# A change to a kernel

A Trainium2 kernel in raw Bass. Each change is traced through the code before it is run; then its result is given, and at the end why.

## The inputs

The reference program's inputs, by name, type and shape:

~~~text
x: float32 [16, 256, 512]
ctx_1024: float32 [16, 256, 512]
L0_attn_ln_gamma: float32 [512]
L0_attn_ln_beta: float32 [512]
L0_attn_Wq: float32 [512, 512]
L0_attn_bq: float32 [512]
L0_attn_Wk: float32 [512, 512]
L0_attn_bk: float32 [512]
L0_attn_Wv: float32 [512, 512]
L0_attn_bv: float32 [512]
L0_attn_Wo: float32 [512, 512]
L0_attn_bo: float32 [512]
L0_xattn_Wq: float32 [512, 1024]
L0_xattn_Wk: float32 [512, 1024]
L0_xattn_Wv: float32 [512, 1024]
L0_xattn_Wo: float32 [1024, 512]
L0_ffn_Wr: float32 [512, 8]
L0_ffn_W1: float32 [8, 512, 2048]
L0_ffn_b1: float32 [8, 2048]
L0_ffn_W2: float32 [8, 2048, 512]
L0_ffn_b2: float32 [8, 512]
~~~

## The kernel

This version passes the check below. Parts that the changes do not touch are left out, as marked.

~~~python
from contextlib import ExitStack
import concourse.bass as bass
from concourse import mybir
P = 128
F32 = mybir.dt.float32
F32R = mybir.dt.float32r
BF16 = mybir.dt.bfloat16
I32 = mybir.dt.int32
ALU = mybir.AluOpType
ACT = mybir.ActivationFunctionType
AX = mybir.AxisListType
EPS = 1e-5
MASKED = -1e30
B, L, D = 16, 256, 512
T = L // P
KT = D // P
HEADS = 16
# ... lines 18 to 20 left out
def fp(ap):
    return ap.bitcast(F32)
# ... lines 23 to 33 left out
def stand(eng, sem, value, stood):
    eng.wait_ge(sem, value)
    eng.sem_inc(stood, 1)
D1 = D // HEADS
# ... lines 38 to 57 left out
    return sum(n for n, by in map(spare_uses, steps) if by in released_by)
# ... lines 59 to 66 left out
        bank, before = self.n % 2, self.past[self.n]
# ... lines 68 to 71 left out
def self_attention(nc, x, gamma, beta, weights, biases, rope, x1, ahead):
    with ExitStack() as ctx:
        def sb(name, shape, dt=F32):
            return ctx.enter_context(nc.sbuf_tensor(name, shape, dt))
        def sem(name):
            return ctx.enter_context(nc.semaphore(name))
        def banks(name, n):
            return [ctx.enter_context(nc.psum_tensor(f"{name}{i}", [P, 512], F32)) for i in range(n)]
        halves = [[sb(f"a_w{e}{i}", [P, KT, D], F32R) for e in "hl"] for i in range(4)]
        wh, wl = [w[0] for w in halves], [w[1] for w in halves]
        bias = [sb(f"a_bias{i}", [P, D]) for i in range(4)]
        ident = sb("a_ident", [P, P])
        identb = sb("a_identb", [P, P], BF16)
        causal = sb("a_causal", [P, P], BF16)
        tables = sb("a_rope", [P, 2, 2, T, D1])
# ... lines 87 to 92 stand in the diff
            scaled = [sctx.enter_context(nc.sbuf_tensor(f"a_scaled{i}", [P, KT, D], F32)) for i in range(3)]
            gcol = sctx.enter_context(nc.sbuf_tensor("a_gcol", [P, KT], F32))
# ... lines 95 to 100 stand in the diff
            w_hi = sctx.enter_context(nc.semaphore("a_w_hi"))
            rep_ready = sctx.enter_context(nc.semaphore("a_rep_ready"))
            bw_ready = sctx.enter_context(nc.semaphore("a_bw_ready"))
            block = sctx.enter_context(nc.Block())
# ... lines 105 to 118 stand in the diff
                pool.memset(identb[:, :], 0.0).then_inc(made, 1)
                pool.memset(causal[:, :], 0.0).then_inc(made, 1)
                pool.memset(half[:, :], -0.5)
                pool.memset(acc[:, :, :], 0.0)
                pool.memset(o[:, :, :], 0.0)
                pool.wait_ge(made, 3)
                pool.affine_select(ident[:, :], ident[:, :], [[-1, P]], ALU.not_equal, 1.0, base=0, channel_multiplier=1)
                pool.affine_select(identb[:, :], identb[:, :], [[-1, P]], ALU.not_equal, 1.0, base=0, channel_multiplier=1)
# ... lines 127 to 148 stand in the diff
                    act.wait_ge(w_in[i], 16)
                    if i < 3:
                        act.wait_ge(w_scaled, i + 1)
                    act.activation(wh[i][:, :, :], (raw[i] if i == 3 else scaled[i])[:, :, :], ACT.Copy).then_inc(w_hi, 1)
            @block.tensor
            def _(pe):
                pe.wait_ge(rep_ready, 1)
                for i in range(3):
                    pe.wait_ge(w_in[i], 16)
                    bank = (F_ps[0], F_ps[1], S_ps[0])[i]
# ... lines 159 to 165 stand in the diff
        turned = [sb(f"a_turned{i}", [P, D]) for i in range(2)]
        stack = [[sb(f"a_stack{i}{t}", [P, HEADS, 4, D1], F32R) for t in range(T)] for i in range(2)]
        stackT = [sb(f"a_stackT{i}", [P, HEADS, L], F32R) for i in range(2)]
        v = [sb(f"a_v{t}", [P, HEADS, 2, D1], F32R) for t in range(T)]
        vfull = [sb(f"a_vfull{t}", [P, D]) for t in range(T)]
        negmax = sb("a_negmax", [P, 2, 4])
        probs = [sb(f"a_probs{i}", [P, 512]) for i in range(2)]
        sums = sb("a_sums", [P, T, HEADS])
        pTh = [sb(f"a_pTh{i}", [P, 4, P], F32R) for i in range(2)]
        pTl = [sb(f"a_pTl{i}", [P, 4, P], F32R) for i in range(2)]
        rsum = sb("a_rsum", [P, T, 4])
        osum = sb("a_osum", [P, T, 4, D1])
        oTh = [sb(f"a_oTh{t}", [P, KT, P], F32R) for t in range(T)]
        oTl = [sb(f"a_oTl{t}", [P, KT, P], F32R) for t in range(T)]
        bn = sb("a_bn", [P, 2, T, 6])
# ... lines 181 to 191 stand in the diff
                                for by in (("dve", "act"), ("dve",), ("act",))))
        def spare_first():
            return SpareBanks(0, 0, 0)
        def spare_last():
            return spare(B - 1, LAST1)
        def wait_spare(eng, before, first):
            by, count = before
            if not (first and isinstance(count, int) and count <= 0):
                eng.wait_ge(s["f_" + by], count)
# ... lines 201 to 208 stand in the diff
                sp.dma_start(x1[b + 1].rearrange("(t p) d -> p t d", p=P), acc[:, :, :]).then_inc(s["out_done"], 16)
            def load_acc(b):
# ... lines 211 to 217 stand in the diff
                store(b - 1)
                load_acc(b)
            load_xs(B - 1, spare(B - 2, to_nz).ready)
            for b in (B - 2, B - 1):
                store(b - 1)
                load_acc(b)
            sp.wait_ge(s["f_ready"], spare(B - 1).ready)
            for destination, source, arrived in ahead:
                sp.dma_start(destination, source).then_inc(arrived, 16)
            store(B - 1)
            sp.wait_ge(s["out_done"], 16 * (B + 1))
        @block.gpsimd
        def _(pool):
            pool.sem_inc(s["turned_ready"], 2)
            pool.sem_inc(s["base_ready"], 1)
            def rsqrt(own, which, ready):
                pool.tensor_scalar(ve[:, which, :], mv[:, which, :, 1], EPS, None, ALU.add).then_inc(s["own_pool"], 1)
                pool.wait_ge(s["own_pool"], own.next())
                pool.tensor_tensor(rstd[:, which, :], ve[:, which, :], half[:, :], ALU.pow).then_inc(ready, 1)
            def turn(own, by_dve, n, i):
# ... lines 238 to 242 left out
                pool.wait_ge(s["f_dve"], by_dve)
                pool.wait_ge(s["turned_ready"], n + 1)
                pool.tensor_tensor(turn_cos[:, :].rearrange("p (h d) -> p h d", h=HEADS),
                                   biased[i % 2][:, :].rearrange("p (h d) -> p h d", h=HEADS), cos, ALU.mult)
                for e in range(2):
                    last = pool.tensor_tensor(sn[:, :, :, e], b4[:, :, :, 1 - e],
                                              sin[:, :, e].unsqueeze(1).to_broadcast([P, HEADS, D1 // 2]), ALU.mult)
                last.then_inc(s["own_pool"], 1)
                pool.wait_ge(s["turned_lo"], n)
                pool.wait_ge(s["own_pool"], own.next())
                pool.tensor_tensor(turned[i % 2][:, :], turn_cos[:, :], turn_sin[:, :], ALU.add).then_inc(s["turned_ready"], 1)
            def body(b, order, ring, own):
                for step in order:
# ... lines 256 to 258 left out
                    if step[0] == "nstat":
                        stand(pool, s["stat"], b + step[1] + 1, s["stood"])
                        rsqrt(own, 0, s["rstd_ready"])
# ... lines 262 to 264 left out
                    elif step[0] == "pstat":
                        stand(pool, s["stat2"], b + 1, s["stood"])
                        rsqrt(own, 1, s["rstd2_ready"])
                    elif step[0] == "base":
                        pool.wait_ge(s["acc_in"], 16 * (b + 1))
                        pool.tensor_tensor(acc[:, :, :], acc[:, :, :], bias[3][:, :].unsqueeze(1).to_broadcast([P, T, D]),
                                           ALU.add).then_inc(s["base_ready"], 1)
# ... lines 272 to 278 left out
        def _(act):
            act.sem_inc(s["exp_done"], 2)
            def body(b, order, ring):
                u0 = NU1 * b
                for step in order:
                    n, by = spare_uses(step)
                    uses = [ring.next(by) for _ in range(n)]
                    if step[0] == "S":
                        u = step[1]
                        t, heads, g = UNITS1[u]
                        act.wait_ge(s["max_ready"], u0 + u + 1)
                        act.wait_ge(s["t_ready"], u0 + u + 1)
                        nj = P * (t + 1)
                        for j, h in enumerate(heads):
                            last = act.activation(probs[u % 2][:, j * nj:(j + 1) * nj], S_ps[u % 2][:, j * nj:(j + 1) * nj],
                                                  ACT.Exp, bias=negmax[:, u % 2, j:j + 1], accum_out=sums[:, t, h:h + 1])
                        last.then_inc(s["exp_done"], 1)
                    elif step[0] == "T":
                        u = step[1]
                        act.wait_ge(s["t_ready"], u0 + u + 3)
                        act.wait_ge(s["pv_done"], u0 + u + 1)
                        act.activation(pTh[u % 2][:, :, :], T_ps[u % 2][:, :], ACT.Copy).then_inc(s["p_hi"], 1)
                    elif step[0] == "nz":
                        for j, (bank, ready, _) in enumerate(uses):
                            act.wait_ge(s["f_ready"], ready)
                            act.activation(zh[:, 2 * j:2 * j + 2, :], F_ps[bank][:, :], ACT.Copy).then_inc(s["z_hi"], 1)
                    elif step[0] == "nstack":
                        i = step[1]
                        w, t = i % 2, i // 2
                        act.wait_ge(s["turned_ready"], 4 * (b + 1) + i + 3)
                        places = stack[w][t][:, :, 0:2, :] if w == 0 else stack[w][t][:, :, 0:4:2, :]
                        act.activation(places, turned[i % 2][:, :].rearrange("p (h d) -> p h d", h=HEADS).unsqueeze(2)
                                       .to_broadcast([P, HEADS, 2, D1]), ACT.Copy).then_inc(s["turned_hi"], 1)
                    elif step[0] == "nturn":
                        g, w = step[1:]
                        for t, (bank, ready, _) in enumerate(uses if w == 0 else []):
                            act.wait_ge(s["f_ready"], ready)
                            act.activation(stackT[w][:, 4 * g:4 * g + 4, t * P:(t + 1) * P], F_ps[bank][:, :]
                                           .rearrange("p (h q) -> p h q", h=4), ACT.Copy).then_inc(s["f_act"], 1)
                    elif step == ("nval", 0):
                        filled = ring.made["dve"]
                    elif step[0] in ("split", "nsplit"):
                        t = step[1]
                        act.wait_ge(s["pv_done"], NU1 * (b + (step[0] == "nsplit")) + 2)
                        act.wait_ge(s["f_dve"], filled if t == 0 else spare(b).made["dve"] - after(ORDER1, ("nval", 1)))
                        act.activation(v[t][:, :, 0, :], vfull[t][:, :].rearrange("p (h d) -> p h d", h=HEADS), ACT.Copy).then_inc(s["v_hi"], 1)
                    elif step[0] == "pot":
                        t = step[1]
                        bank, ready, _ = uses[0]
                        act.wait_ge(s["f_ready"], ready)
                        act.activation(oTh[t][:, :, :], F_ps[bank][:, :], ACT.Copy).then_inc(s["ot_hi"], 1)
# ... lines 330 to 335 left out
        def _(dve):
            dve.sem_inc(s["turned_lo"], 2)
            dve.sem_inc(s["v_lo"], 2)
            dve.sem_inc(s["p_lo"], 2)
            dve.sem_inc(s["o_ready"], 2)
            def own_step(own, last):
                last.then_inc(s["own_dve"], 1)
                stand(dve, s["own_dve"], own.next(), s["stood"])
            def outputs(b, g, own):
                dve.wait_ge(s["pv_done"], NU1 * b + 3 * g + 3 + 2)
                dve.wait_ge(s["o_ready"], 4 * b + g + 2)
# ... lines 347 to 349 left out
                dve.tensor_tensor(o[:, :, 4 * D1 * g:4 * D1 * (g + 1)].rearrange("p t (h d) -> p t h d", h=4), osum[:, :, :, :],
                                  rsum[:, :, :].unsqueeze(3).to_broadcast([P, T, 4, D1]), ALU.mult).then_inc(s["o_ready"], 1)
            def body(b, order, ring, own):
                u0 = NU1 * b
                for step in order:
# ... lines 355 to 366 left out
                        dve.tensor_tensor(pTl[u % 2][:, :, :], T_ps[u % 2][:, :].rearrange("p (a q) -> p a q", a=4), fp(pTh[u % 2][:, :, :]), ALU.subtract).then_inc(s["p_lo"], 1)
# ... lines 368 to 378 left out
                    elif step[0] in ("nnorm", "pnorm"):
                        which, rows, n, done = (0, xs, b + step[1] + 1, "z_ready") if step[0] == "nnorm" else (1, acc, b + 1, "out_ready")
# ... lines 381 to 395 left out
                        dve.tensor_tensor(biased[i % 2][:, :], F_ps[bank][:, :], bias[i % 2][:, :], ALU.add).then_inc(s["f_dve"], 1)
# ... lines 397 to 403 left out
                        dve.tensor_tensor(vfull[t][:, :], F_ps[bank][:, :], bias[2][:, :], ALU.add).then_inc(s["f_dve"], 1)
# ... lines 405 to 413 left out
                        dve.tensor_tensor(oTl[t][:, :, :], F_ps[bank][:, :].rearrange("p (a q) -> p a q", a=KT), fp(oTh[t][:, :, :]), ALU.subtract).then_inc(s["f_dve"], 1)
# ... lines 415 to 419 left out
                        dve.scalar_tensor_tensor(acc[:, t, :], acc[:, t, :], 2.0, F_ps[bank][:, :], ALU.mult, ALU.add).then_inc(s["f_dve"], 1)
# ... lines 421 to 434 left out
            def turned_lo(b, i):
# ... lines 436 to 447 left out
        def _(pe):
            pe.sem_inc(s["t_ready"], 2)
            pe.sem_inc(s["pv_done"], 2)
            def body(b, order, ring, first):
                u0 = NU1 * b
                split = {}
                for step in order:
                    n, by = spare_uses(step)
                    uses = [ring.next(by) for _ in range(n)]
                    if step[0] == "S":
# ... lines 458 to 460 left out
                        pe.wait_ge(s["exp_done"], u0 + u + 1)
                        if u == 0:
                            pe.wait_ge(s["f_act"], spare(b).made["act"])
                            pe.wait_ge(s["f_dve"], spare(b).made["dve"] - after(ORDER1, ("nturn", 3, 1)))
# ... lines 465 to 467 left out
                        pe.matmul(S_ps[u % 2][:, :].rearrange("p (h j) -> p h j", j=nj)[:, :, nj - P:nj], identb[:, :],
                                  causal[:, :].unsqueeze(1).to_broadcast([P, len(heads), P]), start=False, stop=True).then_inc(s["s_ready"], 1)
                    elif step[0] == "T":
                        u = step[1]
                        pe.wait_ge(s["exp_done"], u0 + u + 3)
                        pe.wait_ge(s["p_lo"], u0 + u + 1)
                        for a in range(4):
                            last = pe.transpose(T_ps[u % 2][:, a * P:(a + 1) * P], probs[u % 2][:, a * P:(a + 1) * P], ident[:, :])
                        last.then_inc(s["t_ready"], 1)
                    elif step[0] == "V":
                        u = step[1]
                        t, heads, g = UNITS1[u]
                        pe.wait_ge(s["p_lo"], u0 + u + 3)
                        if u < T:
                            pe.wait_ge(s["v_lo"], 2 * b + u + 1 + 2)
                        if u % 3 == 0:
                            pe.wait_ge(s["o_ready"], 4 * b + g + 1)
# ... lines 485 to 490 left out
                        last.then_inc(s["pv_done"], 1)
                    elif step[0] == "nz":
                        pe.wait_ge(s["z_ready"], b + 2)
                        for j, (bank, _, before) in enumerate(uses):
                            wait_spare(pe, before, first)
                            for a in range(2):
                                for t in range(T):
                                    k = 2 * j + a
                                    last = pe.transpose(F_ps[bank][:, a * L + t * P:a * L + (t + 1) * P],
                                                        xs[:, t, k * P:(k + 1) * P], ident[:, :])
                            last.then_inc(s["f_ready"], 1)
                    elif step[0] == "nproj" or step[0] == "nval":
# ... lines 503 to 506 left out
                        if step == ("nproj", 0):
                            pe.wait_ge(s["f_dve"], ring.made["dve"] - 1)
                        for k in range(KT):
                            last = product3(pe, F_ps[bank][:, :], (zh[:, k, t * P:(t + 1) * P], zl[:, k, t * P:(t + 1) * P]),
                                            (wh[w][:, k, :], wl[w][:, k, :]), k == 0, k == KT - 1)
                        last.then_inc(s["f_ready"], 1)
                    elif step[0] == "nturn":
                        g, w = step[1:]
                        if (g, w) == (0, 0):
                            pe.wait_ge(s["turned_lo"], 4 * (b + 2) + 2)
                        for t, (bank, _, before) in enumerate(uses):
                            wait_spare(pe, before, first)
                            for a in range(4):
                                last = pe.transpose(F_ps[bank][:, a * P:(a + 1) * P], fp(stack[w][t][:, 4 * g + a, :, :]), ident[:, :])
                            last.then_inc(s["f_ready"], 1)
                    elif step[0] == "pot":
# ... lines 523 to 526 left out
                        pe.wait_ge(s["o_ready"], 4 * b + 2)
                        for k in range(KT):
                            last = pe.transpose(F_ps[bank][:, k * P:(k + 1) * P], o[:, t, k * P:(k + 1) * P], ident[:, :])
                        last.then_inc(s["f_ready"], 1)
                    elif step[0] == "py":
# ... lines 532 to 534 left out
                        pe.wait_ge(s["f_dve"], split[t])
                        for k in range(KT):
                            last = product3(pe, F_ps[bank][:, :], (oTh[t][:, k, :], oTl[t][:, k, :]),
                                            (wh[3][:, k, :], wl[3][:, k, :]), k == 0, k == KT - 1)
                        last.then_inc(s["f_ready"], 1)
# ... lines 540 to 546 left out
PAIRS = HEADS // 2
WINDOW = 128
ORDER2 = []
for _m in range(PAIRS - 1):
# ... lines 551 to 561 left out
def cross_attention(nc, x1, context, weights, x2, x2T, pooled_out, raw, w_in):
    with ExitStack() as ctx:
        def sb(name, shape, dt=F32):
            return ctx.enter_context(nc.sbuf_tensor(name, shape, dt))
        def sem(name):
            return ctx.enter_context(nc.semaphore(name))
        def banks(name, n):
            return [ctx.enter_context(nc.psum_tensor(f"{name}{i}", [P, 512], F32)) for i in range(n)]
        xs = sb("c_xs", [P, 2, T, D])
# ... lines 571 to 575 left out
        rows = [KT, KT, KT, PAIRS]
        cols = [EMBED, EMBED, EMBED, D]
        wh = [sb(f"c_wh{i}", [P, rows[i], cols[i]], F32R) for i in range(4)]
        wl = [sb(f"c_wl{i}", [P, rows[i], cols[i]], F32R) for i in range(4)]
# ... lines 580 to 582 left out
        half = sb("c_half", [P, T])
        pooled = sb("c_pooled", [P, KT, B + 1])
        qh = [sb(f"c_qh{i}", [P, 2, L], F32R) for i in range(2)]
        ql = [sb(f"c_ql{i}", [P, 2, L], F32R) for i in range(2)]
        kh = [sb(f"c_kh{i}", [P, L], F32R) for i in range(2)]
        kl = [sb(f"c_kl{i}", [P, L], F32R) for i in range(2)]
        acc = sb("c_acc", [P, T, D])
# ... lines 590 to 605 stand in the diff
                    last = pool.memset(m[:, :], 0.0)
                last.then_inc(made, 1)
                pool.memset(half[:, :], -0.5)
                for m in (acc[:, :, :], mv[:, :, :], rstd[:, :]):
                    pool.memset(m, 0.0)
                for i in range(2):
                    pool.memset(fp(qh[i][:, :, :]), 0.0)
                    pool.memset(fp(ql[i][:, :, :]), 0.0)
                pool.wait_ge(made, 1)
                for m in (ident, identb):
# ... lines 616 to 632 stand in the diff
        pTl = [sb(f"c_pTl{i}", [P, 4, P], F32R) for i in range(2)]
        rsum = sb("c_rsum", [P, T, 2])
        o = sb("c_o", [P, T, 2, D2])
        oTh = [sb(f"c_oTh{i}", [P, L], F32R) for i in range(2)]
# ... lines 637 to 646 stand in the diff
        def turn_banks(b):
            return SpareBanks(24 * b, 24 * b + 2, 0)
        def turn_uses(kind):
# ... lines 650 to 668 stand in the diff
                sp.dma_start(acc[:, :, :], rows_of(x1, b + 1)).then_inc(s["acc_in"], 16)
            def store(b):
                sp.wait_ge(s["out_ready"], b + 2)
                sp.dma_start(rows_of(x2, b + 1), acc[:, :, :]).then_inc(s["out_done"], 16)
            def store_transposed(b):
# ... lines 674 to 680 stand in the diff
            batch(B - 1, False)
            store(B - 1)
            store_transposed(B)
            sp.wait_ge(s["s_dve"], 8 + 10 * (B - 1) + 4)
            sp.dma_start(pooled_out, pooled[:, :, :]).then_inc(s["pooled_done"], 16)
            sp.wait_ge(s["pooled_done"], 16)
            sp.wait_ge(s["out_done"], 16 * (B + 1))
            sp.wait_ge(s["outT_done"], 16 * (B + 2))
        @block.gpsimd
        def _(pool):
            pool.sem_inc(s["rstd_ready"], 1)
            with pool.Fori(0, B) as b:
                stand(pool, s["stat"], b + 1, s["stood"])
                pool.tensor_scalar(ve[:, :], mv[:, :, 1], EPS, None, ALU.add).then_inc(s["own_pool"], 1)
                pool.wait_ge(s["own_pool"], b + 1)
                pool.tensor_tensor(rstd[:, :], ve[:, :], half[:, :], ALU.pow).then_inc(s["rstd_ready"], 1)
        @block.scalar
        def _(act):
            act.sem_inc(s["exp_done"], 2)
            def body(b, order, ring, turns, first):
                for kind, i in order:
# ... lines 702 to 704 left out
                    if kind == "S":
                        act.wait_ge(s["max_ready"], 16 * b + i + 1)
                        for j in range(2):
                            last = act.activation(probs[i % 2][:, j, :], S_ps[uses[0][0]][:, j * L:(j + 1) * L], ACT.Exp,
                                                  bias=negmax[:, i % 2, j:j + 1], accum_out=sums[:, i % 2, i - i % 2 + j:i - i % 2 + j + 1])
                        last.then_inc(s["exp_done"], 1)
                    elif kind in ("T", "ot"):
                        bank, ready, _ = uses[0]
                        act.wait_ge(s["t_ready"], ready)
                        to, n = (pTh[i % 2][:, :, :], 512) if kind == "T" else (oTh[i % 2][:, :], L)
                        act.activation(to, T_ps[bank][:, 0:n], ACT.Copy).then_inc(s["t_hi"], 1)
                    elif kind in ("prj", "nprj"):
                        act.wait_ge(s["f_ready"], project_count(b, kind, i))
                        for j in range(2):
                            h = slice(j * D2, (j + 1) * D2)
                            act.activation(qh[i % 2][h, j, :], F_ps[h, 0:L], ACT.Copy, scale=D2 ** -0.5)
                        act.activation(kh[i % 2][:, :], F_ps[:, L:2 * L], ACT.Copy).then_inc(s["f_hi"], 1)
                    elif kind == "nx":
                        bank, ready, _ = uses[0]
                        act.wait_ge(s["s_ready"], ready)
                        act.activation(inTh[:, i // 2, 2 * (i % 2):2 * (i % 2) + 2, :], S_ps[bank][:, :], ACT.Copy).then_inc(s["n_hi"], 1)
                    elif kind == "nv":
                        bank, ready, _ = uses[0]
                        act.wait_ge(s["s_ready"], ready)
                        if not first:
                            act.wait_ge(s["pv_done"], PAIRS * (b + 1))
                        act.activation(v[i // 2][:, 8 * (i % 2):8 * (i % 2) + 8, 0, :], S_ps[bank][:, :]
                                       .rearrange("p (h d) -> p h d", h=8), ACT.Copy).then_inc(s["n_hi"], 1)
                    elif kind in ("xt", "lxt"):
                        bank, ready, _ = uses[0]
                        act.wait_ge(s["outT_done"], 16 * (b + (kind == "lxt") + 1))
                        act.wait_ge(s["s_ready"], ready)
                        act.activation(outT[:, 2 * i:2 * i + 2, :], S_ps[bank][:, :], ACT.Copy).then_inc(s["outT_ready"], 1)
# ... lines 738 to 742 left out
        def _(dve):
            dve.sem_inc(s["t_dve"], 2)
            dve.sem_inc(s["f_dve"], 1)
            dve.sem_inc(s["o_ready"], 1)
            dve.sem_inc(s["y_dve"], 1)
            def outputs(b, m, own):
                dve.wait_ge(s["pv_done"], PAIRS * b + m + 1)
                dve.wait_ge(s["o_ready"], PAIRS * b + m + 1)
                dve.reciprocal(rsum[:, :, :], sums[:, :, 2 * m:2 * m + 2])
                dve.tensor_reduce(o[:, :, :, :].rearrange("p t h d -> p (t h) d"), O_ps[:, :]
                                  .rearrange("p (g e d) -> p g d e", e=2, d=D2), AX.X, ALU.add).then_inc(s["own_dve"], 1)
                stand(dve, s["own_dve"], own.next(), s["stood"])
                dve.tensor_tensor(o[:, :, :, :], o[:, :, :, :], rsum[:, :, :].unsqueeze(3).to_broadcast([P, T, 2, D2]),
                                  ALU.mult).then_inc(s["o_ready"], 1)
            def body(b, order, ring, turns, own):
                for kind, i in order:
# ... lines 759 to 761 left out
                    if kind == "S":
                        bank, ready, _ = uses[0]
                        dve.wait_ge(s["s_ready"], ready)
                        dve.wait_ge(s["exp_done"], 16 * b + i + 1)
                        dve.tensor_reduce(negmax[:, i % 2, :], S_ps[bank][:, :].rearrange("p (h j) -> p h j", h=2),
                                          AX.X, ALU.max, negate=True).then_inc(s["max_ready"], 1)
                    elif kind in ("T", "ot"):
                        bank, ready, _ = uses[0]
                        dve.wait_ge(s["t_hi"], ready)
                        if kind == "T":
                            dve.tensor_tensor(pTl[i % 2][:, :, :], T_ps[bank][:, :].rearrange("p (a q) -> p a q", a=4),
                                              fp(pTh[i % 2][:, :, :]), ALU.subtract).then_inc(s["t_dve"], 1)
                        else:
                            dve.tensor_tensor(oTl[i % 2][:, :], T_ps[bank][:, 0:L], fp(oTh[i % 2][:, :]), ALU.subtract).then_inc(s["t_dve"], 1)
# ... lines 776 to 778 left out
                    elif kind in ("prj", "nprj"):
                        dve.wait_ge(s["f_hi"], project_count(b, kind, i))
                        for j in range(2):
                            h = slice(j * D2, (j + 1) * D2)
                            dve.scalar_tensor_tensor(ql[i % 2][h, j, :], F_ps[h, 0:L], D2 ** -0.5, fp(qh[i % 2][h, j, :]),
                                                     ALU.mult, ALU.subtract)
                        dve.tensor_tensor(kl[i % 2][:, :], F_ps[:, L:2 * L], fp(kh[i % 2][:, :]), ALU.subtract).then_inc(s["f_dve"], 1)
                    elif kind == "nx":
                        bank, _, _ = uses[0]
                        half_of = (slice(None), i // 2, slice(2 * (i % 2), 2 * (i % 2) + 2))
                        dve.wait_ge(s["n_hi"], 8 * (b + 1) + i + 1)
                        dve.tensor_tensor(inTl[half_of], S_ps[bank][:, :].rearrange("p (a q) -> p a q", a=2), fp(inTh[half_of]),
                                          ALU.subtract).then_inc(s["s_dve"], 1)
                    elif kind == "nv":
                        bank, _, _ = uses[0]
                        dve.wait_ge(s["n_hi"], 8 * (b + 1) + 4 + i + 1)
                        h = slice(8 * (i % 2), 8 * (i % 2) + 8)
                        dve.tensor_tensor(v[i // 2][:, h, 1, :], S_ps[bank][:, :].rearrange("p (h d) -> p h d", h=8),
                                          fp(v[i // 2][:, h, 0, :]), ALU.subtract).then_inc(s["s_dve"], 1)
                    elif kind in ("xt", "lxt"):
                        bank, _, _ = uses[0]
                        entry = b + (kind == "lxt")
                        dve.wait_ge(s["outT_ready"], 2 * entry + i + 1)
                        dve.tensor_reduce(pooled[:, 2 * i:2 * i + 2, entry], S_ps[bank][:, :].rearrange("p (a q) -> p a q", a=2),
                                          AX.X, ALU.add).then_inc(s["s_dve"], 1)
                    elif kind in ("norm", "lnorm"):
# ... lines 805 to 807 left out
                        last.then_inc(s["out_ready"], 1)
                    elif (kind, i) == ("y", PAIRS - 1):
                        dve.wait_ge(s["acc_in"], 16 * (b + 1))
                        dve.wait_ge(s["y_ready"], b + 1)
                        for t in range(T):
                            last = dve.tensor_tensor(acc[:, t, :], Y_ps[t][:, :], acc[:, t, :], ALU.add)
                        last.then_inc(s["y_dve"], 1)
                        dve.wait_ge(s["y_dve"], b + 2)
# ... lines 816 to 930 left out
FC = 4
FT = FF // P // FC
RING = 4
# ... lines 934 to 940 left out
def route(nc, pooled_in, wr, banks, table, etab, btab, newtab):
    with ExitStack() as ctx:
        def sb(name, shape, dt=F32):
            return ctx.enter_context(nc.sbuf_tensor("r_" + name, shape, dt))
# ... lines 945 to 1033 left out
def experts(nc, x2, x2T, pooled_in, wr, w1, b1, w2, b2, out):
    with ExitStack() as ctx:
        def sb(name, shape, dt=F32):
            return ctx.enter_context(nc.sbuf_tensor("e_" + name, shape, dt))
        def sem(name):
            return ctx.enter_context(nc.semaphore("e_" + name))
        def banks(name, n):
            return [ctx.enter_context(nc.psum_tensor(f"e_{name}{i}", [P, 512], F32)) for i in range(n)]
# ... lines 1042 to 1071 left out
        raw = [sb(f"raw{i}", [P, 4, 512]) for i in range(RING)]
        wh = {"w1": [sb(f"w1h{c}", [P, KT, 512], F32R) for c in range(FC)], "w2": [sb(f"w2h{c}", [P, FT, D], F32R) for c in range(FC)]}
        wl = {"w1": [sb(f"w1l{c}", [P, KT, 512], F32R) for c in range(FC)], "w2": [sb(f"w2l{c}", [P, FT, D], F32R) for c in range(FC)]}
# ... lines 1075 to 1089 left out
        w_in = [sem(f"w_in{i}") for i in range(RING)]
# ... lines 1091 to 1152 left out
                pool.sem_inc(s["stood"], 1)
# ... lines 1154 to 1164 left out
                pool.tensor_scalar(ve[:, :], mv[:, :, 1], EPS, None, ALU.add).then_inc(s["own_pool"], 1)
                pool.wait_ge(s["own_pool"], 2 * n + 1)
                pool.tensor_tensor(rstd[:, :], ve[:, :], half[:, :], ALU.pow).then_inc(s["own_pool"], 1)
# ... lines 1168 to 1183 left out
        def _(act):
# ... lines 1185 to 1190 left out
            def hidden(n, c):
                if c == 0:
                    act.wait_ge(s["b1_ready"], n + 1)
                for j in range(2):
# ... lines 1195 to 1197 left out
                    for a in range(2):
                        last = act.activation(hf[j][:, a, :], H_ps[2 * (c % 2) + j][:, a * L:(a + 1) * L], ACT.Gelu,
                                              bias=b1cur[:, FT * c + 2 * j + a:FT * c + 2 * j + a + 1])
# ... lines 1201 to 1207 left out
                act.sem_inc(s["w_hi"], 1)
# ... lines 1209 to 1215 left out
            def body(n, order, new):
                for kind, i in order:
# ... lines 1218 to 1228 left out
                    elif kind == "nx":
# ... lines 1230 to 1232 left out
                        act.activation(xh[:, :, :], xraw[:, :, :], ACT.Copy).then_inc(s["x_hi"], 1)
# ... lines 1234 to 1239 left out
        def _(dve):
            dve.sem_inc(s["w_lo"], RING)
            dve.sem_inc(s["x_lo"], 1)
            dve.sem_inc(s["h_lo"], 2)
            dve.sem_inc(s["base_ready"], 1)
            dve.sem_inc(s["y_read"], 1)
            def split(n, chunk):
                kind, c = chunk
                k = CHUNKS.index(chunk)
                dve.wait_ge(s["w_hi"], chunk_no(n, chunk) + 1)
                dve.tensor_tensor(wl[kind][c][:, :, :], raw[k % RING][:, :, :], fp(wh[kind][c][:, :, :]), ALU.subtract).then_inc(s["w_lo"], 1)
            def hidden(n, c):
                for j in range(2):
                    g = 2 * (FC * n + c) + j
                    dve.wait_ge(s["h_hi"], g + 1)
                    dve.tensor_tensor(hl[c % 2][:, 2 * j:2 * j + 2, :], hf[j][:, :, :], fp(hh[c % 2][:, 2 * j:2 * j + 2, :]),
                                      ALU.subtract).then_inc(s["h_lo"], 1)
            def in_place(n, chunk):
                dve.wait_ge(s["w_lo"], chunk_no(n, chunk) + RING)
                dve.sem_inc(s["w_lo"], 1)
# ... lines 1260 to 1264 left out
            def body(n, order, new):
                for kind, i in order:
# ... lines 1267 to 1274 left out
                    elif kind == "nx":
                        dve.wait_ge(s["x_hi"], n + 2)
                        dve.tensor_tensor(xl[:, :, :], xraw[:, :, :], fp(xh[:, :, :]), ALU.subtract).then_inc(s["x_lo"], 1)
                    elif kind == "base":
                        dve.wait_ge(s["acc_in"], 16 * (n + 1))
                        dve.wait_ge(s["b2_in"], 16 * (n + 1))
                        dve.wait_ge(s["weight_ready"], n + 1)
                        for t in range(T):
                            last = dve.scalar_tensor_tensor(acc[:, t, :], b2cur[:, :], wcur[:, 0:1], acc[:, t, :], ALU.mult, ALU.add)
                        last.then_inc(s["base_ready"], 1)
                    elif kind == "end":
                        dve.wait_ge(s["base_ready"], n + 2)
                        dve.wait_ge(s["y_done"], FC * (n + 1))
                        for t in range(T):
                            last = dve.scalar_tensor_tensor(acc[:, t, :], Y_ps[t][:, :], wcur[:, 0:1], acc[:, t, :], ALU.mult, ALU.add)
# ... lines 1290 to 1293 left out
                        last.then_inc(s["own_dve"], 1)
                        stand(dve, s["own_dve"], n + 1, s["stood"])
                        for t in range(T):
                            last = dve.bn_aggr(mv[:, t, :], bn[:, t, :])
                        last.then_inc(s["stat"], 1)
# ... lines 1299 to 1304 left out
        def _(pe):
            def hidden(n, c):
                pe.wait_ge(s["w_lo"], chunk_no(n, ("w1", c)) + RING + 1)
                if c == 0:
                    pe.wait_ge(s["x_lo"], n + 2)
                for j in range(2):
                    g = 2 * (FC * n + c) + j
                    pe.wait_ge(s["gelu_done"], g + 1)
                    for a in range(2):
                        f = slice((2 * j + a) * P, (2 * j + a + 1) * P)
                        for k in range(KT):
                            last = product3(pe, H_ps[2 * (c % 2) + j][:, a * L:(a + 1) * L], (wh["w1"][c][:, k, f], wl["w1"][c][:, k, f]),
                                            (xh[:, k, :], xl[:, k, :]), k == 0, k == KT - 1)
                    last.then_inc(s["h_ready"], 1)
            def result(n, c):
                pe.wait_ge(s["w_lo"], chunk_no(n, ("w2", c)) + RING + 1)
# ... lines 1321 to 1323 left out
                for a in range(FT):
                    for t in range(T):
                        q = slice(t * P, (t + 1) * P)
                        last = product3(pe, Y_ps[t][:, :], (hh[c % 2][:, a, q], hl[c % 2][:, a, q]), (wh["w2"][c][:, a, :], wl["w2"][c][:, a, :]),
# ... lines 1328 to 1351 left out
NAMES = (["x", "ctx_1024"] + ["L0_attn_" + n for n in ATTN] + ["L0_xattn_W" + c for c in "qkvo"]
         + ["L0_ffn_" + n for n in ("Wr", "W1", "b1", "W2", "b2")])
def decoder_layer(nc, a, out):
    x1 = nc.dram_tensor("x1", (B + 1, L, D), F32).ap()
    x2 = nc.dram_tensor("x2", (B + 1, L, D), F32).ap()
    x2T = nc.dram_tensor("x2T", (B + 1, P, KT, L), F32).ap()
    pooled = nc.dram_tensor("pooled", (P, KT, B + 1), F32).ap()
    with nc.sbuf_tensor("c_raw", [P, 3, KT * EMBED], F32) as raw:
        pass
    with ExitStack() as ctx:
        w_in = [ctx.enter_context(nc.semaphore(f"c_w_in{i}")) for i in range(4)]
        cross_weights = [a["L0_xattn_W" + c] for c in "qkvo"]
        ahead = [(raw[:, i, :].rearrange("p (t n) -> p t n", t=KT), cross_weights[i].rearrange("(t p) n -> p t n", p=P), w_in[i])
                 for i in range(3)]
        self_attention(nc, a["x"], a["L0_attn_ln_gamma"], a["L0_attn_ln_beta"], [a["L0_attn_W" + c] for c in "qkvo"],
                       [a["L0_attn_b" + c] for c in "qkvo"], a["rope"], x1, ahead)
        cross_attention(nc, x1, a["ctx_1024"], cross_weights, x2, x2T, pooled, raw, w_in)
    experts(nc, x2, x2T, pooled, a["L0_ffn_Wr"], a["L0_ffn_W1"], a["L0_ffn_b1"], a["L0_ffn_W2"], a["L0_ffn_b2"], out)
def kernel(**inputs):
    import numpy as _np
# ... lines 1372 to 1382 left out
    out = nc.dram_tensor("out_0_dram", (B, L, D), F32, kind="ExternalOutput").ap()
# ... lines 1384 to 1386 left out
~~~

## The check

Each version is built for the chip and then run in the instruction-level simulator with its race detector on. The run must end, and the outputs must be finite and agree with the reference within bounds. A version can fail by a data race, a semaphore race, a deadlock, NaN or inf, wrong values, a read of memory that it has not written, or a refusal by the build. The simulator fills memory that was never written with NaN and refuses most reads of bytes that still belong to an earlier tile. The race detector takes semaphore waits and drains, with what follows from them, as order. Queue order serves between TensorE's matmuls and transposes, except in the row-tile case below; on another engine it does not order a compute instruction's write after an earlier compute instruction's read, whatever the distance. It also counts as data races, when nothing orders them, two engines on one PSUM bank and 32-partition quadrant, reads included; two matmuls from different row tiles of one tiling mode into one bank and quadrant; and two Pool instructions in which different Q7 cores both read or both write the same 16 partitions, the cores being counted from each operand's start partition. A wait on an engine's compute instruction covers its earlier compute instructions. Most reads of SBUF or PSUM bytes last written under another tensor's name are refused, padding included.

## Change 1, to the kernel above

~~~diff
--- before.py
+++ after.py
@@ -87,6 +87,12 @@
         half = sb("a_half", [P, T])
         acc = sb("a_acc", [P, T, D])
         o = sb("a_o", [P, T, D])
+        xs = sb("a_xs", [P, T, D])
+        names = ["xs_in", "acc_in", "out_done", "stat", "rstd_ready", "z_ready", "f_ready", "f_dve", "f_act", "z_hi",
+                 "turned_ready", "turned_hi", "turned_lo", "v_hi", "v_lo",
+                 "s_ready", "max_ready", "exp_done", "t_ready", "p_hi", "p_lo", "pv_done", "o_ready",
+                 "ot_hi", "base_ready", "stat2", "rstd2_ready", "out_ready", "own_dve", "own_pool", "stood"]
+        s = {n: sem("a_" + n) for n in names}
         S_ps, T_ps, O_ps, F_ps = banks("a_S", 2), banks("a_T", 2), banks("a_O", 2), banks("a_F", 2)
         with ExitStack() as sctx:
             raw = [sctx.enter_context(nc.sbuf_tensor(f"a_raw{i}", [P, KT, D], F32)) for i in range(4)]
@@ -95,6 +101,7 @@
             bcol = sctx.enter_context(nc.sbuf_tensor("a_bcol", [P, KT], F32))
             brep = sctx.enter_context(nc.sbuf_tensor("a_brep", [P, KT, P], F32))
             w_in = [sctx.enter_context(nc.semaphore(f"a_w_in{i}")) for i in range(4)]
+            cols_in = sctx.enter_context(nc.semaphore("a_cols_in"))
             small_in = sctx.enter_context(nc.semaphore("a_small_in"))
             made = sctx.enter_context(nc.semaphore("a_made"))
             w_scaled = sctx.enter_context(nc.semaphore("a_w_scaled"))
@@ -105,14 +112,15 @@
             @block.sync
             def _(sp):
                 with nc.allow_non_contiguous_dma("gamma and beta as columns, once"):
-                    sp.dma_start(gcol[:, :], gamma.rearrange("(t p) -> p t", p=P)).then_inc(small_in, 16)
-                    sp.dma_start(bcol[:, :], beta.rearrange("(t p) -> p t", p=P)).then_inc(small_in, 16)
+                    sp.dma_start(gcol[:, :], gamma.rearrange("(t p) -> p t", p=P)).then_inc(cols_in, 16)
+                    sp.dma_start(bcol[:, :], beta.rearrange("(t p) -> p t", p=P)).then_inc(cols_in, 16)
                 for i in range(4):
                     sp.dma_start(raw[i][:, :, :], weights[i].rearrange("(t p) n -> p t n", p=P)).then_inc(w_in[i], 16)
                 for i in range(4):
                     sp.dma_start(bias[i][:, :], biases[i].partition_broadcast(P)).then_inc(small_in, 16)
                 sp.dma_start(tables[:, :, :, :, :], rope).then_inc(small_in, 16)
-                sp.wait_ge(small_in, 16 * 7)
+                sp.dma_start(xs[:, :, :], x[0].rearrange("(t p) d -> p t d", p=P)).then_inc(s["xs_in"], 16)
+                sp.wait_ge(small_in, 16 * 5)
             @block.gpsimd
             def _(pool):
                 pool.memset(ident[:, :], 0.0).then_inc(made, 1)
@@ -127,22 +135,26 @@
                 pool.affine_select(causal[:, :], causal[:, :], [[-1, P]], ALU.is_ge, MASKED, base=0, channel_multiplier=1)
             @block.vector
             def _(dve):
-                dve.wait_ge(small_in, 16 * 7)
+                dve.wait_ge(cols_in, 32)
                 dve.tensor_copy(brep[:, :, :], bcol[:, :].unsqueeze(2).to_broadcast([P, KT, P])).then_inc(rep_ready, 1)
+                def scale(i):
+                    dve.wait_ge(w_in[i], 16)
+                    for t in range(KT):
+                        last = dve.tensor_scalar(scaled[i][:, t, :], raw[i][:, t, :], gcol[:, t:t + 1], None, ALU.mult)
+                    last.then_inc(w_scaled, 1)
+                scale(0)
                 for i in range(4):
-                    full = raw[i] if i == 3 else scaled[i]
-                    dve.wait_ge(w_in[i], 16)
-                    if i < 3:
-                        for t in range(KT):
-                            last = dve.tensor_scalar(full[:, t, :], raw[i][:, t, :], gcol[:, t:t + 1], None, ALU.mult)
-                        last.then_inc(w_scaled, 1)
+                    if i < 2:
+                        scale(i + 1)
+                    if i == 3:
+                        dve.wait_ge(w_in[3], 16)
                     dve.wait_ge(w_hi, i + 1)
-                    dve.tensor_tensor(wl[i][:, :, :], full[:, :, :], fp(wh[i][:, :, :]), ALU.subtract)
-                    if i == 3:
-                        dve.tensor_scalar(bias[3][:, :], bias[3][:, :], 0.5, None, ALU.mult)
-                    if i < 3:
-                        dve.wait_ge(bw_ready, i + 1)
-                        dve.tensor_tensor(bias[i][:, :], (F_ps[0], F_ps[1], S_ps[0])[i][:, :], bias[i][:, :], ALU.add)
+                    dve.tensor_tensor(wl[i][:, :, :], (raw[3] if i == 3 else scaled[i])[:, :, :], fp(wh[i][:, :, :]), ALU.subtract)
+                dve.wait_ge(small_in, 16 * 5)
+                for i in range(3):
+                    dve.wait_ge(bw_ready, i + 1)
+                    dve.tensor_tensor(bias[i][:, :], (F_ps[0], F_ps[1], S_ps[0])[i][:, :], bias[i][:, :], ALU.add)
+                dve.tensor_scalar(bias[3][:, :], bias[3][:, :], 0.5, None, ALU.mult)
             @block.scalar
             def _(act):
                 for i in range(4):
@@ -159,7 +171,6 @@
                     for t in range(KT):
                         last = pe.matmul(bank[:, :], brep[:, t, :], raw[i][:, t, :], start=t == 0, stop=t == KT - 1)
                     last.then_inc(bw_ready, 1)
-        xs = sb("a_xs", [P, T, D])
         zh, zl = sb("a_zh", [P, KT, L], F32R), sb("a_zl", [P, KT, L], F32R)
         biased = [sb(f"a_biased{i}", [P, D]) for i in range(2)]
         turn_cos, turn_sin = sb("a_turn_cos", [P, D]), sb("a_turn_sin", [P, D])
@@ -181,11 +192,6 @@
         mv = sb("a_mv", [P, 2, T, 2])
         ve = sb("a_ve", [P, 2, T])
         rstd = sb("a_rstd", [P, 2, T])
-        names = ["xs_in", "acc_in", "out_done", "stat", "rstd_ready", "z_ready", "f_ready", "f_dve", "f_act", "z_hi",
-                 "turned_ready", "turned_hi", "turned_lo", "v_hi", "v_lo",
-                 "s_ready", "max_ready", "exp_done", "t_ready", "p_hi", "p_lo", "pv_done", "o_ready",
-                 "ot_hi", "base_ready", "stat2", "rstd2_ready", "out_ready", "own_dve", "own_pool", "stood"]
-        s = {n: sem("a_" + n) for n in names}
         block = ctx.enter_context(nc.Block())
         def spare(b, order=()):
             return SpareBanks(*(uses_in(FIRST1, *by) + uses_in(ORDER1, *by) * b + uses_in(order, *by)
@@ -201,8 +207,7 @@
         @block.sync
         def _(sp):
             def load_xs(b, transposed):
-                if transposed is not None:
-                    sp.wait_ge(s["f_ready"], transposed)
+                sp.wait_ge(s["f_ready"], transposed)
                 sp.dma_start(xs[:, :, :], x[b].rearrange("(t p) d -> p t d", p=P)).then_inc(s["xs_in"], 16)
             def store(b):
                 sp.wait_ge(s["out_ready"], b + 2)
@@ -211,7 +216,6 @@
                 sp.wait_ge(s["out_done"], 16 * (b + 1))
                 sp.dma_start(acc[:, :, :], x[b].rearrange("(t p) d -> p t d", p=P)).then_inc(s["acc_in"], 16)
             to_nz = ORDER1[:ORDER1.index(("nz",)) + 1]
-            load_xs(0, None)
             load_xs(1, T)
             with sp.Fori(0, B - 2) as b:
                 load_xs(b + 2, spare(b, to_nz).ready)
@@ -590,16 +594,38 @@
         mv = sb("c_mv", [P, T, 2])
         rstd = sb("c_rstd", [P, T])
         S_ps, T_ps, F_ps, O_ps, Y_ps = banks("c_S", 2), banks("c_T", 2), banks("c_F", 1)[0], banks("c_O", 1)[0], banks("c_Y", 2)
+        names = ["xs_in", "acc_in", "out_done", "outT_done", "pooled_done", "s_ready", "s_dve", "exp_done", "max_ready", "n_hi",
+                 "t_ready", "t_hi", "t_dve", "f_ready", "f_hi", "f_dve", "pv_done", "o_ready", "y_ready", "y_dve",
+                 "stat", "rstd_ready", "out_ready", "outT_ready", "own_dve", "own_pool", "stood"]
+        s = {n: sem("c_" + n) for n in names}
+        def rows_of(tensor, b):
+            return tensor[b].rearrange("(t p) d -> p t d", p=P)
+        def load_inputs(sp, b):
+            sp.dma_start(xs[:, 0, :, :], rows_of(x1, b + 1)).then_inc(s["xs_in"], 16)
+            sp.dma_start(xs[:, 1, :, :], rows_of(context, b)).then_inc(s["xs_in"], 16)
         with ExitStack() as sctx:
-            unsplit = [raw[:, i % 3, :].rearrange("p (t n) -> p t n", t=rows[i]) for i in range(4)]
+            raw_o = sctx.enter_context(nc.sbuf_tensor("c_raw_o", [P, PAIRS // 2, D], F32))
+            pieces = [(i, slice(0, KT), raw[:, i, :].rearrange("p (t n) -> p t n", t=KT)) for i in range(3)]
+            pieces += [(3, slice(0, PAIRS // 2), raw_o[:, :, :]),
+                       (3, slice(PAIRS // 2, PAIRS), raw[:, 0, PAIRS // 2 * D:].rearrange("p (t n) -> p t n", n=D))]
+            arrived = [16, 16, 16, 16, 32]
             made = sctx.enter_context(nc.semaphore("c_made"))
             w_hi = sctx.enter_context(nc.semaphore("c_w_hi"))
             w_lo = sctx.enter_context(nc.semaphore("c_w_lo"))
             block = sctx.enter_context(nc.Block())
+            def low(eng, n):
+                i, tiles, where = pieces[n]
+                eng.wait_ge(w_hi, n + 1)
+                return eng.tensor_tensor(wl[i][:, tiles, :], where, fp(wh[i][:, tiles, :]), ALU.subtract)
             @block.sync
             def _(sp):
+                def load_wo(piece):
+                    _, tiles, where = piece
+                    sp.dma_start(where, weights[3].rearrange("(t p) n -> p t n", p=P)[:, tiles, :]).then_inc(w_in[3], 16)
+                load_wo(pieces[3])
                 sp.wait_ge(w_lo, 1)
-                sp.dma_start(unsplit[3], weights[3].rearrange("(t p) n -> p t n", p=P)).then_inc(w_in[3], 16)
+                load_wo(pieces[4])
+                load_inputs(sp, 0)
             @block.gpsimd
             def _(pool):
                 for m in (ident, identb, far[0], far[1]):
@@ -616,17 +642,18 @@
                     pool.affine_select(m[:, :], m[:, :], [[-1, P]], ALU.not_equal, 1.0, base=0, channel_multiplier=1)
                 pool.affine_select(far[0][:, :], far[0][:, :], [[-1, P]], ALU.is_ge, MASKED, base=0, channel_multiplier=1)
                 pool.affine_select(far[1][:, :], far[1][:, :], [[1, P]], ALU.is_ge, MASKED, base=0, channel_multiplier=-1)
+                pool.wait_ge(w_in[1], 16)
+                low(pool, 1)
             @block.vector
             def _(dve):
-                for i in range(4):
-                    dve.wait_ge(w_in[i], 16)
-                    dve.wait_ge(w_hi, i + 1)
-                    dve.tensor_tensor(wl[i][:, :, :], unsplit[i], fp(wh[i][:, :, :]), ALU.subtract).then_inc(w_lo, 1)
+                for n in (0, 2, 3, 4):
+                    dve.wait_ge(w_in[pieces[n][0]], arrived[n])
+                    low(dve, n).then_inc(w_lo, 1)
             @block.scalar
             def _(act):
-                for i in range(4):
-                    act.wait_ge(w_in[i], 16)
-                    act.activation(wh[i][:, :, :], unsplit[i], ACT.Copy).then_inc(w_hi, 1)
+                for n, (i, tiles, where) in enumerate(pieces):
+                    act.wait_ge(w_in[i], arrived[n])
+                    act.activation(wh[i][:, tiles, :], where, ACT.Copy).then_inc(w_hi, 1)
         negmax = sb("c_negmax", [P, 2, 2])
         sums = sb("c_sums", [P, T, HEADS])
         pTh = [sb(f"c_pTh{i}", [P, 4, P], F32R) for i in range(2)]
@@ -637,10 +664,6 @@
         oTl = [sb(f"c_oTl{i}", [P, L], F32R) for i in range(2)]
         bn = sb("c_bn", [P, T, 6])
         ve = sb("c_ve", [P, T])
-        names = ["xs_in", "acc_in", "out_done", "outT_done", "pooled_done", "s_ready", "s_dve", "exp_done", "max_ready", "n_hi",
-                 "t_ready", "t_hi", "t_dve", "f_ready", "f_hi", "f_dve", "pv_done", "o_ready", "y_ready", "y_dve",
-                 "stat", "rstd_ready", "out_ready", "outT_ready", "own_dve", "own_pool", "stood"]
-        s = {n: sem("c_" + n) for n in names}
         block = ctx.enter_context(nc.Block())
         def score_banks(b):
             return SpareBanks(8 + 26 * b, 8 + 10 * b, 2 + 16 * b)
@@ -650,19 +673,13 @@
             return 1 if kind in ("T", "ot") else 0
         def project_count(b, kind, m):
             return PAIRS * (b + (kind == "nprj")) + m + 1
-        def rows_of(tensor, b):
-            return tensor[b].rearrange("(t p) d -> p t d", p=P)
         @block.sync
         def _(sp):
             sp.sem_inc(s["outT_done"], 16)
-            def load_inputs(b, transposed):
-                if transposed is not None:
-                    sp.wait_ge(s["s_ready"], transposed)
-                sp.dma_start(xs[:, 0, :, :], rows_of(x1, b + 1)).then_inc(s["xs_in"], 16)
-                sp.dma_start(xs[:, 1, :, :], rows_of(context, b)).then_inc(s["xs_in"], 16)
             def batch(b, more):
                 if more:
-                    load_inputs(b + 1, 4 if isinstance(b, int) else 8 + 26 * (b - 1) + to_nx)
+                    sp.wait_ge(s["s_ready"], 4 if isinstance(b, int) else 8 + 26 * (b - 1) + to_nx)
+                    load_inputs(sp, b + 1)
                 store(b - 1)
                 store_transposed(b)
                 sp.wait_ge(s["out_done"], 16 * (b + 1))
@@ -674,7 +691,6 @@
                 sp.wait_ge(s["outT_ready"], 2 * b + 2)
                 sp.dma_start(x2T[b], outT[:, :, :]).then_inc(s["outT_done"], 16)
             to_nx = sum(score_uses(kind)[0] for kind, _ in ORDER2[:ORDER2.index(("nx", 3)) + 1])
-            load_inputs(0, None)
             batch(0, True)
             with sp.Fori(1, B - 1) as b:
                 batch(b, True)
~~~

### Trace

1. The diff, in order.
   - Self hunk 1: `xs` and the semaphore dictionary `s` are made before the setup scope.
   - Hunks 2 and 3: new semaphore `cols_in`. The gamma and beta loads count on it, `small_in` falls from 7 transfers to 5, and `xs` for batch 0 is loaded in setup.
   - Hunk 4: DVE setup is reordered around `scale(i)`, and the bias adds come last.
   - Hunks 5 to 8: the old `xs`, `names` and `load_xs(0, None)` go.
   - Cross hunk 1: `s`, `rows_of` and `load_inputs` move up. Wo is split into pieces 3 (`raw_o`) and 4 (upper half of `raw[:, 0]`), both on `w_in[3]`. `load_inputs(sp, 0)` goes into setup.
   - Cross hunk 2: `low` for piece 1 goes to Pool, DVE does 0, 2, 3, 4, and ACT walks five pieces.
   - Remaining hunks: the old definitions and `load_inputs(0, None)` go.

2. `cols_in` and `small_in`. Two DMAs add 16 each to `cols_in`, and its only wait is `dve.wait_ge(cols_in, 32)`, the total. `small_in` gets four biases and the tables, 5 × 16 = 80, and both waits are `16 * 5`. No wait asks for a part of a sum, so neither can be met by the wrong transfer.

3. DVE setup in self, by hand. `scale(0)` waits `w_in[0]` and makes `w_scaled` 1. At i=0, `scale(1)` makes it 2, then `w_hi >= 1` precedes `wl[0]`. At i=1, `scale(2)` makes it 3, then `w_hi >= 2`. At i=2 the wait is `w_hi >= 3`; at i=3 it is `w_in[3]` and `w_hi >= 4`. ACT for piece i needs `w_scaled >= i + 1`, always supplied before DVE waits on that `w_hi`, so there is no cycle. Does DVE read its own `scaled[i]` unordered? `w_hi` follows ACT, which followed `w_scaled`; that chain orders it.

4. Bias adds. `small_in >= 80` covers the bias loads and `bw_ready >= i + 1` covers the three banks `F_ps[0]`, `F_ps[1]`, `S_ps[0]`. PE needs only `rep_ready` and `w_in[i]`. The halving of `bias[3]` also comes after the 80, so the moved lines keep their inputs.

5. Early `xs` in self. Its bytes lie outside the setup scope, so nothing in that scope shares them. The DMA adds 16 to `xs_in`, as the removed `load_xs(0, None)` did. `load_xs(1, T)` still waits `f_ready >= T` before overwriting. The count and names are unchanged.

6. Cross: does the early `c_xs` load hit weights not yet split? `raw` is a released tensor of 3 × 4096 × 4 = 48 KiB, and `c_xs`, the first tensor printed in `cross_attention`, takes 2 × 2 × 512 × 4 = 8 KiB. If both start at one address, `c_xs` covers `raw[:, 0, 0:2048]`. Piece 4 uses `raw[:, 0, 2048:]`, which is disjoint. The load follows `sp.wait_ge(w_lo, 1)`, DVE's `low` of piece 0, itself after `w_hi >= 1`. Both readers of `raw[:, 0]` are done by then. Lines 571 to 575 are left out, so the rest of the overlay is not visible.

7. Source of that load: `x1[1]`. Self's SP ends with `sp.wait_ge(s["out_done"], 16 * (B + 1))`, so all of `x1` has landed first.

8. Pool's `low(pool, 1)`: waits `w_in[1] >= 16` and `w_hi >= 2`, reads `raw[:, 1]` and `wh[1]`, writes `wl[1]`. All operands are in SBUF from partition 0, so PSUM is not involved and each Q7 core keeps its own 16 partitions. The Trainium skill does not say whether a Pool subtract may write float32r; that stays an open, lesser risk. Nothing in setup reads `wl[1]`, and `w_lo` is stepped by DVE alone.

9. `w_in[3]`, by values. `load_wo(pieces[3])` issues a DMA into `raw_o`, +16. Then `sp.wait_ge(w_lo, 1)`, then `load_wo(pieces[4])` issues a DMA into `raw[:, 0, 2048:]`, +16 on the same semaphore. `arrived` is `[16, 16, 16, 16, 32]`: for n=3, ACT and DVE both wait `w_in[3] >= 16`, and for n=4 both wait 32.

10. Is piece 3 known to have landed before piece 4 is issued? The only line between is the `w_lo >= 1` wait. `w_lo` 1 comes from DVE n=0, which needs `w_in[0]` and `w_hi` 1, and ACT n=0 needs `w_in[0]`. The piece 3 DMA is nowhere in that chain. Weights 0 to 2 were loaded ahead in self, so `w_lo` can reach 1 very soon after piece 3 is issued.

11. Could the shared SP queue order the two? The Trainium skill's DMA page says it does not: completion is not FIFO per issuing engine, up to 16 engines each add 1, and two in-flight DMAs sharing a semaphore let the later one's increments fill the earlier one's count. So `w_in[3] >= 16` can be reached with, say, 10 from piece 3 and 6 from piece 4. ACT would then read parts of `raw_o` not landed. The wait is one that different increments can meet.

12. Does a later line close it? ACT reaches n=3 after n=2, which needs only `w_in[2]` and its own queue. DVE n=3 has the same 16 and `w_hi >= 4`, and ACT supplies that `w_hi` after the same weak wait. Nothing holds piece 4 back until the n=3 waits are passed. The 32 wait is a total and sound; the 16 wait is not.

13. Space: `raw_o` is 4 × 512 × 4 = 8 KiB and is freed before the main tensors are made. Cross `xs_in` still receives 32 for batch 0, and the batch 0 refill keeps its `s_ready >= 4` wait.

14. Weighing. The self half holds together and the cross overlay is consistent. The fault is the partial wait on `w_in[3]`, with two increments unordered with it. The unordered read of `raw_o` is the same fault seen as a data race, so B is the nearest rival; a refusal of Pool's float32r output is a weaker one. The forecast is a semaphore race on `c_w_in3`.

Verdict before the run: it fails with a semaphore race (chance of passing: 14 in 100).

### Result

The version failed with a semaphore race.

~~~text
SemaphoreRace: SP (I-2319) increments semaphore 103:c_w_in3 from 16 to 32 and is not ordered after Activation (I-2375)'s wait for it >= 16, which can be met by SP (I-2317) (incremented it to 16) and also by this update: on hardware the wait may pass after either.
~~~

## Trying a fix

Steps 9 to 11 found it: I-2317 is piece 3's load, I-2319 piece 4's, and I-2375 waits on ACT for `c_w_in3` at `arrived[3]`, 16. DVE's wait has the same slip. Each piece needs its own semaphore; ordering the loads would also serve, but would make piece 4 wait.

~~~diff
--- before.py
+++ after.py
@@ -609,5 +609,5 @@
             pieces += [(3, slice(0, PAIRS // 2), raw_o[:, :, :]),
                        (3, slice(PAIRS // 2, PAIRS), raw[:, 0, PAIRS // 2 * D:].rearrange("p (t n) -> p t n", n=D))]
-            arrived = [16, 16, 16, 16, 32]
+            arrived = [*w_in, sctx.enter_context(nc.semaphore("c_wo_in"))]
             made = sctx.enter_context(nc.semaphore("c_made"))
             w_hi = sctx.enter_context(nc.semaphore("c_w_hi"))
@@ -620,10 +620,10 @@
             @block.sync
             def _(sp):
-                def load_wo(piece):
-                    _, tiles, where = piece
-                    sp.dma_start(where, weights[3].rearrange("(t p) n -> p t n", p=P)[:, tiles, :]).then_inc(w_in[3], 16)
-                load_wo(pieces[3])
+                def load_wo(n):
+                    _, tiles, where = pieces[n]
+                    sp.dma_start(where, weights[3].rearrange("(t p) n -> p t n", p=P)[:, tiles, :]).then_inc(arrived[n], 16)
+                load_wo(3)
                 sp.wait_ge(w_lo, 1)
-                load_wo(pieces[4])
+                load_wo(4)
                 load_inputs(sp, 0)
             @block.gpsimd
@@ -648,10 +648,10 @@
             def _(dve):
                 for n in (0, 2, 3, 4):
-                    dve.wait_ge(w_in[pieces[n][0]], arrived[n])
+                    dve.wait_ge(arrived[n], 16)
                     low(dve, n).then_inc(w_lo, 1)
             @block.scalar
             def _(act):
                 for n, (i, tiles, where) in enumerate(pieces):
-                    act.wait_ge(w_in[i], arrived[n])
+                    act.wait_ge(arrived[n], 16)
                     act.activation(wh[i][:, tiles, :], where, ACT.Copy).then_inc(w_hi, 1)
         negmax = sb("c_negmax", [P, 2, 2])
~~~

Each of the five semaphores now gets one transfer of 16, and every wait asks for that total, so no other load can meet it. The waits still form no cycle: piece 4 needs only `w_lo` at 1. One more semaphore is used, against the 256 on the core, of which some are reserved. What remains is a fault hidden behind the first, such as an overlay of `c_xs` in the left-out lines or Pool's float32r subtract; both look unlikely. Chance of passing: 85 in 100.

The patched version passed the check.

The run confirms that no wait in this setup is left open to another piece's increment, and that neither `c_xs` nor Pool's subtract hid a second fault; the patched version was not run on a chip. The patch cures the fault and gives up nothing of the change; its cost is one more semaphore.

## Why change 1 failed

An increment that a wait for at least a count did not count, but that could help to meet it in place of a counted one, is safe only when it is ordered after that wait, or after the increments that the wait counted. The message reports that piece 4's increment is not ordered after the wait, and step 10 shows that it is not ordered after piece 3's landing either. Before the change Wo came in one DMA, so 16 was the total.

On a chip, by the Trainium skill's DMA page, part of each load's engine completions could fill the count, and ACT could split parts of `raw_o` that have not landed.

The trace in hindsight. The forecast was right. Steps 9 to 12 decided it, and they hold.

Some clauses are too wide. Step 3 says ACT for piece i needs `w_scaled >= i + 1`, but that wait stands under `if i < 3`, so piece 3 has none; the conclusion that there is no cycle stands. Step 6's "Both readers of `raw[:, 0]`" fits piece 0 alone: piece 4 is read later, in the bytes that the step calls disjoint. Step 13's "before the main tensors are made" fits only tensors made after the setup scope, such as `negmax` and `pTh`; `xs`, `wh`, `wl` and `acc` are made before it. The recounts hold: 5 × 16 = 80, 3 × 4096 × 4 bytes = 48 KiB, 8 KiB for `c_xs` and for `raw_o`, and piece 4 starting at element 2048.

The patched version keeps the Pool `low(pool, 1)` of step 8, so that float32r doubt is settled for the build and simulator. It also keeps the early `c_xs` load of step 6, which had rested partly on left-out lines.

To carry over. When one load is split into two DMAs that share a semaphore, check that the second DMA is issued only after the first has landed or after every wait for less than the full count has passed; issue order on the SP queue does not give that.
